# A change to a kernel

A Trainium2 kernel in raw Bass. Each change is traced through the code before it is run; then its result is given, and at the end why.

## The inputs

From the reference program:

~~~python
kernel_name = 'mk_gps_d1_gnn_r8_508ab7'
~~~

The reference program's inputs, by name, type and shape:

~~~text
x: float32 [1250, 1024]
src: int32 [20000]
dst: int32 [20000]
L0_gnn_W: float32 [1024, 1024]
L0_gnn_b: float32 [1024]
L0_mix_Wq: float32 [1024, 1024]
L0_mix_bq: float32 [1024]
L0_mix_Wk: float32 [1024, 1024]
L0_mix_bk: float32 [1024]
L0_mix_Wv: float32 [1024, 1024]
L0_mix_bv: float32 [1024]
L0_mix_Wo: float32 [1024, 1024]
L0_mix_bo: float32 [1024]
L0_mix_orf: float32 [256, 64]
L0_ffn_gate_w: float32 [8, 1024]
L0_ffn_gate_b: float32 [8]
L0_ffn_expert_w: float32 [8, 1024, 1024]
L0_ffn_expert_b: float32 [8, 1024]
~~~

## The kernel

This version passes the check below. Parts that the changes do not touch are left out, as marked.

~~~python
from contextlib import ExitStack
import concourse.bass as bass
from concourse import mybir
P = 128
N, D = 1250, 1024
TT = -(-N // P)
NP = TT * P
LAST = N - (TT - 1) * P
KT = D // P
CW = 512
NC = D // CW
H, DK, M = 16, 64, 256
MH = M // P
E = 8
EDGES = 20000
PAIR = 2 * P
PAIRS = -(-EDGES // PAIR) + 1
MAXT = (2 * N + 2 * (P - 1)) // P + 1 + 2 * (E - 2) + 1
CHUNKS = ((0, 512), (512, 512), (1024, NP - 1024))
EPS_LN = 1e-5
# ... lines 21 to 33 left out
ds = bass.ds
RMAX = bass.bass_isa.ReduceOp.max
def gps_layer(nc, x, dst_pairs, src_cols, dst_cols, wg, bg, wq, bq, wk, bk, wv, bv, wo, bo, orf,
# ... lines 37 to 39 left out
    y1 = nc.dram_tensor("y1_scratch", [NC, TT, P, CW], F32, kind="Internal").ap()
    ctx = ExitStack()
    with ctx:
        def sem(name):
            return ctx.enter_context(nc.semaphore(name))
        def keep(name, shape, dt, where=ctx):
            return where.enter_context(nc.sbuf_tensor(name, shape, dt))
        ident = keep("ident", [P, P], F32)
# ... lines 48 to 53 left out
        varx = keep("varx", [P, TT], F32)
        rstd = keep("rstd", [P, TT], F32)
        mhalf = keep("mhalf", [P, TT], F32)
        deg = keep("deg", [P, TT], F32)
        biasT = keep("biasT", [P, 3, KT], F32)
        PB = ctx.enter_context(nc.psum_tensor("PB", [P, 8 * 512], F32))
        s0 = ExitStack()
        xn = keep("xn", [P, TT, D], F32, s0)
        s0.close()
        s0 = ExitStack()
        attnT = keep("attnT", [P, KT, NP], F32, s0)
        s0.close()
        s0 = ExitStack()
        xg = keep("xg", [P, NC, CW], F32, s0)
        s1 = ExitStack()
# ... lines 69 to 78 stand in the diff
        s1.close()
        s0.close()
        slot0 = keep("slot0", [P, D * TT], F32)
        pa = ExitStack()
        xh = keep("xh", [P, KT, NP], F32R, pa)
        xl = keep("xl", [P, KT, NP], F32R, pa)
        hw = keep("hw", [P, 3, 2, KT, P], F32R, pa)
        hraw = keep("hraw", [P, KT, P], F32, pa)
        tk = keep("tk", [P, 2, NP], F32R, pa)
        sk = keep("sk", [P, 2, NP], F32R, pa)
        qphi = keep("qphi", [P, MH, NP], F32, pa)
# ... lines 90 to 101 left out
        s1 = ExitStack()
        axT = keep("axT", [P, KT, NP], F32, s1)
        s1.close()
        x2 = keep("x2", [P, TT, D], F32)
# ... lines 106 to 130 left out
        junk = keep("junk", [P, D], F32, pg)
        dscr = keep("dscr", [P, P], F32, pg)
        scaled = keep("scaled", [P, NP], F32, pg)
        pg.close()
        pr = ExitStack()
        wh = keep("wh", [P, 2, KT, CW], F32R, pr)
        wl = keep("wl", [P, 2, KT, CW], F32R, pr)
        raw = keep("raw", [P, 4, CW], F32, pr)
# ... lines 139 to 149 stand in the diff
        pc.close()
        mwh0 = keep("mwh0", [P, KT, D], F32R)
        pw = ExitStack()
        mraw = [keep(f"mraw{i}", [P, KT, D], F32, pw) for i in range(2)]
        pw.close()
        mwl0 = keep("mwl0", [P, KT, D], F32R)
        mwl1 = keep("mwl1", [P, KT, D], F32R)
# ... lines 157 to 159 left out
        ybuf = keep("ybuf", [P, NC, CW], F32)
        ebb = keep("ebb", [P, D], F32)
        stats = keep("stats", [P, TT, NC, 6], F32)
        aggr = keep("aggr", [P, TT, 2], F32)
        lg = keep("lg", [P, TT, E], F32)
        mx = keep("mx", [P, TT, 8], F32)
        ix = keep("ix", [P, TT, 8], U32)
# ... lines 167 to 172 left out
        oneh = keep("oneh", [P, 2, TT, E], F32)
        both = keep("both", [P, TT, E], F32)
        upper = keep("upper", [P, P], F32)
        thr = keep("thr", [P, E, TT], F32)
        over = keep("over", [P, E, TT], F32)
        cnt = keep("cnt", [P, 4, E], F32)
        tot = keep("tot", [P, TT, E], F32)
        carry = keep("carry", [P, TT, E], F32)
        cnti = keep("cnti", [1, 4, E], I32)
# ... lines 182 to 184 left out
        posa = keep("posa", [P, 2 * TT], F32)
        posr = keep("posr", [P, 2 * TT], F32)
        nums = keep("nums", [P, P], F32)
# ... lines 188 to 193 stand in the diff
        s_x = [sem(f"s_x{t}") for t in range(TT)]
        s_bias = [sem(f"s_bias{i}") for i in range(10)]
        s_const = sem("s_const")
        s_apart = {e.engine: sem(f"s_apart{n}") for n, e in enumerate((nc.scalar, nc.gpsimd, nc.tensor))}
        s_cst2 = sem("s_cst2")
        s_dchain = sem("s_dchain")
# ... lines 200 to 219 left out
        class Rows:
            def __init__(self, name, chunks):
# ... lines 222 to 224 left out
                self.wready = sem(f"{name}_wready")
                self.high = sem(f"{name}_high")
                self.low = sem(f"{name}_low")
                self.done = sem(f"{name}_done")
                self.free = sem(f"{name}_free")
        rg, ro = Rows("rg", NC), Rows("ro", NC)
# ... lines 231 to 233 left out
        o_y = [sem(f"o_y{i}") for i in range(2)]
# ... lines 235 to 260 left out
        s_stats = sem("s_stats")
        s_mean = sem("s_mean")
        s_rstd2 = sem("s_rstd2")
        s_xhat = sem("s_xhat")
        x2t_done = sem("x2t_done")
        x2t_evac = sem("x2t_evac")
        x2n_stored = [sem(f"x2n_stored{i}") for i in range(2)]
        lg_done = sem("lg_done")
        s_gd = sem("s_gd")
        s_ge = sem("s_ge")
        s_route_const = sem("s_route_const")
        s_both = sem("s_both")
        ranks_done = sem("ranks_done")
        s_cnti = sem("s_cnti")
# ... lines 275 to 284 left out
        mw_raw = [sem(f"mw_raw{k}") for k in range(KT)]
# ... lines 286 to 316 left out
        def graph_over(eng):
            eng.wait_ge(y_ready, START + NC * TT)
            eng.wait_ge(rg.high, NC * TT + 2)
            eng.wait_ge(rg.low, NC * TT + 1)
# ... lines 321 to 325 left out
        def _(sp):
# ... lines 327 to 334 left out
            for i, b in enumerate((bk, bv, bq)):
                sp.dma_start(biasT[:, i, :], b).then_inc(s_bias[i], 16)
            def load_weights(r, w):
                for i in range(4):
                    sp.dma_start(raw[:, i, :], w[i // KT, i % KT]).then_inc(r.raw[i], 16)
                with sp.Fori(1, r.chunks * KT // 4) as g:
                    for i in range(4):
                        sp.wait_ge(r.wready, 4 * g - 3 + i)
                        s = 4 * g + i
                        sp.dma_start(raw[:, i, :], w.rearrange("c k p n -> (c k) p n")[ds(s, 1)].rearrange("a p n -> (a p) n")).then_inc(r.raw[i], 16)
# ... lines 345 to 347 left out
            sp.dma_start(bgb[:, :], bg.broadcast_to([P, D])).then_inc(s_bias[3], 16)
            sp.dma_start(bob[:, :], bo.broadcast_to([P, D])).then_inc(s_bias[4], 16)
            for c in range(NC):
                def load_x(t, i):
                    sp.dma_start(xrow[:, i, :], x[ds(P * t, P), c * CW:(c + 1) * CW]).then_inc(g_x[i], 16)
                def store_y(t, i):
                    sp.wait_ge(y_ready, START + TT * c + t + 1)
                    sp.dma_start(y1[c, ds(t, 1)].rearrange("a p n -> (a p) n"), yrow[:, i, :]).then_inc(g_out[i], 16)
                for i in range(2):
                    load_x(i, i)
                if c == 0:
                    load_weights(rg, wg)
                with sp.Fori(0, TT // 2 - 1) as g:
# ... lines 361 to 366 left out
            sp.dma_start(qf[:, 0:M], orf).then_inc(a_orf, 16)
            with sp.Fori(0, KT) as j:
                for i, w in enumerate((wk, wv, wq)):
# ... lines 370 to 404 stand in the diff
                    sp.wait_ge(y_copied[c], T + 3)
                    sp.dma_start(slot_y[ds(T * P, P), c * CW:(c + 1) * CW],
                                 ybuf[:, c, :]).then_inc((z_stored if last else y_stored)[c], 16)
            def expert(e, par, last):
                more, begin = tiles(sp, e)
                with sp.Fori(0, more) as i:
                    store_tile(tile_of(begin + i), e, last)
                T = tile_of(begin + more)
                if not (isinstance(e, int) and e >= E - 2):
                    sp.wait_ge(prod_done, T + 1)
                    load_expert(e + 2, par)
                store_tile(T, e, last)
                if not last:
                    load_bias(e + 1)
            sp.wait_ge(slots_filled, 16 * -(-MAXT * P // NP))
            sp.wait_ge(s_cnti, 1)
            experts(sp, expert)
            for t in range(TT):
                n = LAST if t == TT - 1 else P
                sp.wait_ge(comb_b, t + 1)
                sp.dma_start(out[t * P:t * P + n, :], x2[0:n, t, :]).then_inc(s_out, 16)
            sp.wait_ge(s_out, 16 * TT)
        @block.gpsimd
        def _(pool):
            g = nc.gpsimd
            g.memset(ident[:, :], 0.0).then_inc(s_const, 1)
# ... lines 431 to 447 left out
            g.memset(mhalf[:, :], -0.5).then_inc(s_cst2, 1)
# ... lines 449 to 452 left out
            for r in (rg, ro):
                pool.sem_inc(r.free, 2)
# ... lines 455 to 465 left out
            with pool.Fori(0, TT) as b:
                pool.wait_ge(at_evac, b + 3)
                pool.wait_ge(s_pchain, b + 1)
                g.tensor_tensor(degacc[:, :], degacc[:, :], AT[:, ds(b, 1), :].rearrange("p a n -> p (a n)"), ALU.add).then_inc(s_pchain, 1)
            pool.wait_ge(s_pchain, TT + 1)
            pool.wait_ge(ln_a, 3 * TT)
            g.tensor_scalar(varx[:, :], ssq[:, :], 1.0 / D, EPS_LN, ALU.mult, ALU.add).then_inc(s_degacc, 1)
            pool.wait_ge(s_degacc, 1)
            g.tensor_tensor(rstd[:, :], varx[:, :], mhalf[:, :], ALU.pow).then_inc(s_rstd, 1)
            pool.wait_ge(s_degcol, TT)
            g.tensor_tensor(dis[:, :], deg[:, :], mhalf[:, :], ALU.pow).then_inc(s_dis, 1)
            pool.wait_ge(s_dis, 1)
            g.memset(degacc[:, :], 0.0).then_inc(s_pchain, 1)
            for t in range(TT):
# ... lines 480 to 482 left out
                g.tensor_tensor(degacc[:, :], degacc[:, :], scaled[:, :], ALU.add).then_inc(s_pchain, 1)
            def split_weights(r):
                pool.wait_ge(r.wready, KT)
                for k in range(KT):
                    split_slab(r, 1, k)
            def split_slab(r, c, k):
                cp = c % 2 if isinstance(c, int) else c & 1
                pool.wait_ge(r.raw[k % 4], 16 * (2 * c + k // 4 + 1))
                g.tensor_copy(wh[:, ds(cp, 1), k, :].rearrange("p a n -> p (a n)"), raw[:, k % 4, :]).then_inc(r.whigh, 1)
                pool.wait_ge(r.whigh, KT * c + k + 1)
                g.tensor_tensor(wl[:, ds(cp, 1), k, :].rearrange("p a n -> p (a n)"), raw[:, k % 4, :],
                                wh[:, ds(cp, 1), k, :].rearrange("p a n -> p (a n)").bitcast(F32), ALU.subtract).then_inc(r.wready, 1)
# ... lines 495 to 503 left out
            g.tensor_tensor(orfl[:, :], qf[:, 0:M], orfh[:, :].bitcast(F32), ALU.subtract).then_inc(a_cst, 1)
            def split_head(j, i):
# ... lines 506 to 510 left out
                g.tensor_tensor(hw[:, i, 1], hraw[:, :, :], hw[:, i, 0].bitcast(F32), ALU.subtract).then_inc(a_w, 1)
            for i in range(3):
                split_head(0, i)
            with pool.Fori(0, KT - 1) as j:
                for i in range(3):
# ... lines 516 to 525 stand in the diff
                   allow_small_or_imprecise_dtypes=True).then_inc(s_route_const, 1)
            g.iota(token[:, :], [[P, TT]], base=0, channel_multiplier=1,
                   allow_small_or_imprecise_dtypes=True).then_inc(s_route_const, 1)
            g.memset(upper[:, :], 1.0).then_inc(s_route_const, 1)
            g.iota(nums[:, :], [[1, P]], base=0, channel_multiplier=0,
                   allow_small_or_imprecise_dtypes=True).then_inc(s_route_const, 1)
            g.iota(starts[:, :], [[P, MAXT]], base=0, channel_multiplier=0,
                   allow_small_or_imprecise_dtypes=True).then_inc(s_route_const, 1)
# ... lines 534 to 543 stand in the diff
                    apart(pool)
                    g.tensor_copy(here[:, c:c + 1], slots[:, ds(T, 1)]).then_inc(here_ready, 1)
                    pool.wait_ge(here_ready, 2 * T + c + 1)
# ... lines 547 to 551 left out
            for i in range(2):
                pool.wait_ge(x2n_stored[i], 16 * NC * TT // 2)
# ... lines 554 to 565 left out
            def gather_results(t, i, at, done):
                n = LAST if t == TT - 1 else P
                g.indirect_dma_start(gathered[0:n, at, :], None, slot_y[:, :],
                                     bass.IndirectOffsetOnAxis(ap=pos[0:n, i, t:t + 1], axis=0)).then_inc(done, 16)
# ... lines 570 to 580 left out
        def _(act):
            a = nc.scalar
            for b in range(TT):
# ... lines 584 to 587 left out
                a.mul(negmean[:, b:b + 1], sums[:, b:b + 1], -1.0 / D).then_inc(ln_a, 1)
# ... lines 589 to 593 left out
                a.activation(AT[:, b, :], PB[:, s:s + NP], ACT.Copy).then_inc(at_evac, 1)
            with act.Fori(0, KT // 2) as j2:
                for p in range(2):
                    j = 2 * j2
# ... lines 598 to 617 stand in the diff
            for i in range(2 * TT):
                t, k0 = i // 2, 4 * (i % 2)
                act.wait_ge(xt_done, i + 1)
                if i == 0:
                    graph_over(act)
                a.activation(xh[:, k0:k0 + 4, t * P:(t + 1) * P],
                             bank(i % 4).rearrange("p (k n) -> p k n", k=4), ACT.Copy).then_inc(xt_high, 1)
            act.wait_ge(a_cst, 4)
            act.wait_ge(s_bias[0], 16)
            act.wait_ge(s_bias[1], 16)
            act.wait_ge(s_bias[2], 16)
            act.wait_ge(xt_low, 2 * TT)
            def project(j, i, wi):
# ... lines 631 to 643 left out
                a.activation(sk[64:128, 1, c0:c0 + n], sqf[64:128, 0:n], ACT.Copy).then_inc(s_hi, 1)
# ... lines 645 to 671 left out
                    for i in range(3):
                        project(j + 1, i, 0)
            for i in range(3):
# ... lines 675 to 695 stand in the diff
                act.wait_ge(mt_trans, START + 2 * T + h + 1)
                if not isinstance(T, int):
                    apart(act)
                a.activation(mth[:, 4 * h:4 * h + 4, :], bank(4 + h).rearrange("p (k n) -> p k n", k=4),
                             ACT.Copy).then_inc(mt_high, 1)
            def expert(e, par, last):
                more, begin = tiles(act, e)
                with act.Fori(0, more) as i:
                    for h in range(2):
                        prepare(begin + i + 1, h)
                for h in range(2):
                    prepare(begin + more + 1, h)
                    if not last:
                        for k in range(4 * h, 4 * h + 4):
                            high(e + 1, k, 1 - par)
# ... lines 711 to 715 left out
        def _(dve):
            v = nc.vector
            chain = [0]
            def link(ins):
                chain[0] += 1
                ins.then_inc(s_dchain, 1)
                dve.wait_ge(s_dchain, chain[0])
# ... lines 723 to 746 left out
            with dve.Fori(0, TT) as b:
# ... lines 748 to 750 left out
                with dve.Fori(0, count) as i:
                    at = nc.s_assert_within(first + i, 0, PAIRS - 1, skip_runtime_bounds_check_because="first + count is at most PAIRS")
# ... lines 753 to 767 left out
            for t in range(TT):
                v.tensor_scalar(xn[:, t, :], xn[:, t, :], negmean[:, t:t + 1], rstd[:, t:t + 1], ALU.add,
# ... lines 770 to 772 left out
            with dve.Fori(0, KT // 2) as j2:
# ... lines 774 to 779 left out
            dve.wait_ge(s_ad, 1)
            for t in range(TT):
                dve.wait_ge(s_adcol, t)
# ... lines 783 to 810 stand in the diff
                dve.wait_ge(y_ready, START + T)
                v.scalar_tensor_tensor(out=u1[:, :], in0=bgb[:, ds(c * CW, CW)], scalar=adis[:, ds(t, 1)],
                                       in1=bank(6 + p), op0=ALU.mult, op1=ALU.add).then_inc(rg.free, 1)
                dve.wait_ge(rg.free, T + 3)
                v.scalar_tensor_tensor(out=u2[:, :], in0=u1[:, :], scalar=dis[:, ds(t, 1)],
                                       in1=xrow[:, p, :], op0=ALU.mult, op1=ALU.add).then_inc(g_c, 1)
                dve.wait_ge(g_c, START + T + 1)
                dve.wait_ge(g_out[p], START + 16 * (TT // 2 * c + g))
                v.tensor_tensor(yrow[:, p, :], u2[:, :], bob[:, ds(c * CW, CW)], ALU.add).then_inc(y_ready, 1)
            dve.wait_ge(s_bias[3], 16)
            dve.wait_ge(s_bias[4], 16)
            rows(rg, axT, finish_graph)
            for i in range(2 * TT):
                t, k0 = i // 2, 4 * (i % 2)
# ... lines 825 to 827 left out
                v.tensor_tensor(xl[:, k0:k0 + 4, t * P:(t + 1) * P], bank(i % 4).rearrange("p (k n) -> p k n", k=4),
                                xh[:, k0:k0 + 4, t * P:(t + 1) * P].bitcast(F32), ALU.subtract).then_inc(xt_low, 1)
            dve.wait_ge(a_cst, 4)
            def stack(j, i):
# ... lines 832 to 838 left out
                v.tensor_tensor(tk[0:64, 1, c0:c0 + n], qf[64:128, 0:n], tk[64:128, 1, c0:c0 + n].bitcast(F32),
                                ALU.subtract).then_inc(t_done, 1)
                dve.wait_ge(s_hi, 6 * j + i + 1)
                v.tensor_tensor(sk[64:128, 0, c0:c0 + n], sqf[0:64, 0:n], sk[0:64, 0, c0:c0 + n].bitcast(F32), ALU.subtract)
                v.tensor_tensor(sk[0:64, 1, c0:c0 + n], sqf[64:128, 0:n], sk[64:128, 1, c0:c0 + n].bitcast(F32),
                                ALU.subtract).then_inc(s_done, 1)
            def pair(j, last):
# ... lines 846 to 850 left out
                for h in range(2):
                    for i in range(TT // 2):
                        dve.wait_ge(exp_done, 2 + 22 * j + 5 * h + i + 1)
                        v.tensor_scalar(kphi[:, 2 * i:2 * i + 2, :], kphi[:, 2 * i:2 * i + 2, :], EPS_PHI, None,
                                        ALU.add).then_inc(kph_ready, 1)
# ... lines 856 to 861 left out
                for h in range(2):
                    for i in range(6):
                        c0, n = CHUNKS[i // 2]
                        dve.wait_ge(exp_done, 2 + 22 * j + 10 + 6 * h + i + 1)
                        v.tensor_scalar(qphi[:, i % 2, c0:c0 + n], qphi[:, i % 2, c0:c0 + n], EPS_PHI, None,
                                        ALU.add).then_inc(qph_ready, 1)
# ... lines 868 to 877 left out
                for i, (t0, nt) in enumerate(((0, 3), (3, 3), (6, 2), (8, 2))):
# ... lines 879 to 881 left out
                    v.tensor_copy(attnT[:, ds(j, 1), t0 * P:(t0 + nt) * P].rearrange("p a n -> p (a n)"),
# ... lines 883 to 888 left out
            def finish_residual(c, t, p, T, g):
                dve.wait_ge(o_y[p], 16 * (TT // 2 * c + g + 1))
                half = x2[:, ds(t, 1), ds(c * CW, CW)].rearrange("p a n -> p (a n)")
                v.tensor_tensor(half, bank(6 + p), yrow[:, p, :], ALU.add).then_inc(ro.free, 1)
# ... lines 893 to 926 stand in the diff
            link(v.tensor_copy(ixf[:, :, :], ix[:, :, :]))
            one, two = (ixf[:, :, i:i + 1].rearrange("p t a -> p (t a)") for i in range(2))
            v.tensor_tensor(ab[:, 0, :], one, two, ALU.min).then_inc(s_dchain, 1)
            v.tensor_tensor(ab[:, 1, :], one, two, ALU.max).then_inc(s_dchain, 1)
            chain[0] += 2
            dve.wait_ge(s_dchain, chain[0])
            dve.wait_ge(s_route_const, 7)
            v.tensor_tensor(oneh[:, 0], iota8[:, :, :], spread(ab[:, 0, :]), ALU.is_equal).then_inc(s_dchain, 1)
            v.tensor_tensor(oneh[:, 1], iota8[:, :, :], spread(ab[:, 1, :]), ALU.is_equal).then_inc(s_dchain, 1)
            chain[0] += 2
            dve.wait_ge(s_dchain, chain[0])
            v.tensor_tensor(both[:, :, :], oneh[:, 0], oneh[:, 1], ALU.add).then_inc(s_both, 1)
            dve.wait_ge(ranks_done, 1)
            rank = bank(0, TT * E).rearrange("p (t e) -> p t e", t=TT)
# ... lines 941 to 974 left out
            def prepare(T, h):
                dve.wait_ge(mt_high, 2 * T + h + 1)
                v.tensor_tensor(mtl[:, 4 * h:4 * h + 4, :], bank(4 + h).rearrange("p (k n) -> p k n", k=4),
                                mth[:, 4 * h:4 * h + 4, :].bitcast(F32), ALU.subtract).then_inc(mt_low, 1)
            def copy_out(T, e, i, begin, last):
                for c in range(NC):
# ... lines 981 to 987 left out
                    v.tensor_tensor(ybuf[:, c, :], PB[:, ds((T & 1) * D + c * CW, CW)], ebb[:, c * CW:(c + 1) * CW],
                                    ALU.add).then_inc(y_copied[c], 1)
            def expert(e, par, last):
# ... lines 991 to 995 left out
                for h in range(2):
                    prepare(begin + more + 1, h)
                    if not last:
                        for k in range(4 * h, 4 * h + 4):
                            dve.wait_ge(mw_high, KT * (e + 1) + k + 1)
                            v.tensor_tensor(mwl[1 - par][:, k, :], mraw[1 - par][:, k, :],
                                            mwh[1 - par][:, k, :].bitcast(F32), ALU.subtract).then_inc(mw_ready, 1)
# ... lines 1003 to 1019 left out
            def combine(t, i, at, done):
                n = LAST if t == TT - 1 else P
                v.scalar_tensor_tensor(out=x2[0:n, t, :], in0=gathered[0:n, at, :], scalar=gab[0:n, 0, i, t:t + 1],
                                       in1=x2[0:n, t, :], op0=ALU.mult, op1=ALU.add).then_inc(done, 1)
# ... lines 1024 to 1031 left out
        def _(pe):
            mm = nc.tensor.matmul
# ... lines 1034 to 1061 left out
            for c0, n in CHUNKS:
                ins = mm(PB[:, c0:c0 + n], ones[:, :], degacc[:, c0:c0 + n], start=True, stop=True)
            ins.then_inc(s_deg, 1)
            with pe.Fori(0, KT // 2) as j2:
                for s in range(2):
# ... lines 1067 to 1069 left out
                    for c0, n in CHUNKS:
                        for t in range(TT):
                            ins = mm(PB[:, 1536 * s + c0:1536 * s + c0 + n], xs[:, s, t, :], AT[:, t, c0:c0 + n],
                                     start=(t == 0), stop=(t == TT - 1))
                    ins.then_inc(ax_done, 1)
            pe.wait_ge(s_pchain, 3 * TT + 2)
            pe.wait_ge(ax_evac, KT + 2)
# ... lines 1077 to 1098 stand in the diff
                if i >= 4:
                    pe.wait_ge(xt_low, i - 3)
                for q in range(4):
                    k = 4 * (i % 2) + q
                    ins = nc.tensor.transpose(bank(i % 4)[:, q * P:(q + 1) * P], xn[:, t, k * P:(k + 1) * P], ident[:, :])
# ... lines 1104 to 1122 left out
            def pair(j, last):
# ... lines 1124 to 1131 left out
                def key_features(h, i):
                    f = 5 * h + i
                    pe.wait_ge(exp_done, 22 * j + f + 1)
                    for q in range(2):
                        at = slice((2 * i + q) * P, (2 * i + q + 1) * P)
# ... lines 1137 to 1151 left out
                def query_features(h, i):
# ... lines 1153 to 1160 left out
                    mm(bank(3 + f % 2, n), negr[:, m], sk[:, h, c0:c0 + n], start=False, stop=True).then_inc(phi_done, 1)
# ... lines 1162 to 1193 left out
                def turn(i):
                    t0, nt = ((0, 3), (3, 3), (6, 2), (8, 2))[i]
                    pe.wait_ge(aux_evac, 12 * j + 8 + i + 1)
                    for q in range(nt):
                        ins = nc.tensor.transpose(bank(6 + i % 2)[:, q * P:(q + 1) * P], att[:, t0 + q, :], ident[:, :])
# ... lines 1199 to 1202 left out
                else:
                    def turns(i):
                        for q in range(2 * i, min(2 * i + 2, 4)):
                            turn(q)
# ... lines 1207 to 1231 stand in the diff
            for b, left in ((0, upper), (1, ones)):
                mm(bank(b, (TT - 1) * E), left[:, :], both[:, whole, :].rearrange("p t e -> p (t e)"), start=True, stop=True)
                ins = mm(bank(b)[:, rest * E:TT * E], left[0:LAST, :], both[0:LAST, rest, :], start=True, stop=True)
            ins.then_inc(ranks_done, 1)
            pe.wait_ge(slot_hot, 3)
            for i in range(2 * TT):
                n = LAST if i % TT == TT - 1 else P
                ins = mm(bank(2, MAXT), hotr[0:n, i, :], hott[0:n, i, :], start=(i == 0), stop=(i == 2 * TT - 1))
            ins.then_inc(slots_done, 1)
            def transposes(T, h):
                pe.wait_ge(xg_ready[h], 16 * (T + 1))
                if not isinstance(T, int):
# ... lines 1244 to 1275 left out
def kernel(**inputs):
# ... lines 1277 to 1287 left out
    src = np.pad(a["src"], (0, slots - EDGES), constant_values=-1)
# ... lines 1289 to 1317 left out
~~~

## The check

Each version is built for the chip and then run in the instruction-level simulator with its race detector on. The run must end, and the outputs must be finite and agree with the reference within bounds. A version can fail by a data race, a semaphore race, a deadlock, NaN or inf, wrong values, a read of memory that it has not written, or a refusal by the build. The simulator fills memory that was never written with NaN and refuses most reads of bytes that still belong to an earlier tile.

## Change 1, to the kernel above

~~~diff
--- before.py
+++ after.py
@@ -69,10 +69,6 @@
         mwh1 = keep("mwh1", [P, KT, D], F32R, s1)
         s1.close()
         s1 = ExitStack()
-        xhat = keep("xhat", [P, 2, D], F32, s1)
-        x2T = keep("x2T", [P, 2, KT, P], F32, s1)
-        gw = keep("gw", [P, KT, E], F32, s1)
-        gb = keep("gb", [P, E], F32, s1)
         hotr = keep("hotr", [P, 2 * TT, P], F32, s1)
         hota = keep("hota", [P, 2 * TT, MAXT], F32, s1)
         hott = keep("hott", [P, 2 * TT, MAXT], F32, s1)
@@ -139,11 +135,15 @@
         sth = keep("sth", [P, 2, KT, P], F32R, pr)
         stl = keep("stl", [P, 2, KT, P], F32R, pr)
         yrow = keep("yrow", [P, 2, CW], F32, pr)
-        xrow = keep("xrow", [P, 2, CW], F32, pr)
-        bgb = keep("bgb", [P, D], F32, pr)
-        bob = keep("bob", [P, D], F32, pr)
-        u1 = keep("u1", [P, CW], F32, pr)
-        u2 = keep("u2", [P, CW], F32, pr)
+        pb = ExitStack()
+        xrow = keep("xrow", [P, 2, CW], F32, pb)
+        bgb = keep("bgb", [P, D], F32, pb)
+        bob = keep("bob", [P, D], F32, pb)
+        u1 = keep("u1", [P, CW], F32, pb)
+        u2 = keep("u2", [P, CW], F32, pb)
+        pb.close()
+        xhat = keep("xhat", [P, 2, D], F32, pr)
+        x2T = keep("x2T", [P, 2, KT, P], F32, pr)
         pr.close()
         pc = ExitStack()
         gathered = keep("gathered", [P, 2 * KT, D], F32, pc)
@@ -188,6 +188,8 @@
         starts = keep("starts", [P, MAXT], F32)
         slots = keep("slots", [P, MAXT], I32)
         here = keep("here", [P, NC], I32)
+        gw = keep("gw", [P, KT, E], F32)
+        gb = keep("gb", [P, E], F32)
         def bank(b, n=CW):
             return PB[:, 512 * b:512 * b + n]
         s_edges = [sem(f"s_edges{i}") for i in range(3)]
@@ -370,35 +372,49 @@
                     sp.wait_ge(a_w, START + 3 * j + i)
                     sp.dma_start(hraw[:, :, :], w[ds(j, 1)].rearrange("a p k n -> (a p) k n")).then_inc(a_raw, 16)
             attention_over(sp)
-            for c in range(NC):
-                for i in range(2):
-                    if c:
-                        sp.wait_ge(ro.free, TT * c + 1 + i)
-                    sp.dma_start(yrow[:, i, :], y1[c, i]).then_inc(o_y[i], 16)
-                if c == 0:
-                    load_weights(ro, wo)
-                with sp.Fori(1, TT // 2) as g:
-                    for i in range(2):
-                        sp.wait_ge(ro.free, TT * c + 2 * g + 1 + i)
-                        sp.dma_start(yrow[:, i, :], y1[c, ds(2 * g + i, 1)].rearrange("a p n -> (a p) n")).then_inc(o_y[i], 16)
-            sp.wait_ge(ro.low, NC * TT + 1)
-            sp.wait_ge(ro.high, NC * TT + 2)
-            sp.wait_ge(ro.free, NC * TT + 2)
             sp.dma_start(gw[:, :, :], gate_w).then_inc(s_bias[5], 16)
             sp.dma_start(gb[:, :], gate_b.broadcast_to([P, E])).then_inc(s_bias[6], 16)
+            for i in range(2):
+                sp.dma_start(yrow[:, i, :], y1[0, i]).then_inc(o_y[i], 16)
+            load_weights(ro, wo)
+            with sp.Fori(1, TT // 2) as g:
+                for i in range(2):
+                    sp.wait_ge(ro.free, 2 * g + 1 + i)
+                    sp.dma_start(yrow[:, i, :], y1[0, ds(2 * g + i, 1)].rearrange("a p n -> (a p) n")).then_inc(o_y[i], 16)
+            def load_slab(e, par, k):
+                src = expert_w[e, k] if isinstance(e, int) else expert_w[ds(e, 1), k].rearrange("a p n -> (a p) n")
+                sp.dma_start(mraw[par][:, k, :], src).then_inc(mw_raw[k], 16)
             def load_expert(e, par):
                 for k in range(KT):
-                    src = expert_w[e, k] if isinstance(e, int) else expert_w[ds(e, 1), k].rearrange("a p n -> (a p) n")
-                    sp.dma_start(mraw[par][:, k, :], src).then_inc(mw_raw[k], 16)
+                    load_slab(e, par, k)
             def load_bias(e):
                 sp.dma_start(ebb[:, :], expert_b[ds(e, 1)].broadcast_to([P, D])).then_inc(eb_ready, 16)
-            load_expert(0, 0)
-            load_bias(0)
-            for t in range(TT):
+            def store_x2n(t):
                 sp.wait_ge(s_xhat, t + 1)
                 for c in range(NC):
                     sp.dma_start(x2n_half[c][t * P:(t + 1) * P, :],
                                  xhat[:, t % 2, c * CW:(c + 1) * CW]).then_inc(x2n_stored[t % 2], 16)
+            for t in range(TT):
+                sp.wait_ge(ro.free, TT + t + 1)
+                sp.dma_start(yrow[:, t % 2, :], y1[1, t]).then_inc(o_y[t % 2], 16)
+                if t == 1:
+                    sp.wait_ge(ro.done, TT)
+                    for k in range(KT // 2):
+                        load_slab(0, 0, k)
+                if t >= 3:
+                    store_x2n(t - 3)
+            load_bias(0)
+            sp.wait_ge(ro.done, NC * TT)
+            for k in range(KT // 2, KT):
+                load_slab(0, 0, k)
+            for t in range(TT - 3, TT):
+                store_x2n(t)
+            sp.wait_ge(ro.low, NC * TT)
+            sp.wait_ge(ro.high, NC * TT)
+            sp.wait_ge(ro.free, NC * TT + 2)
+            sp.wait_ge(x2t_done, 2 * TT)
+            for i in range(2):
+                sp.wait_ge(x2n_stored[i], 16 * NC * TT // 2)
             load_expert(1, 1)
             def store_tile(T, e, last):
                 for c in range(NC):
@@ -516,10 +532,6 @@
                     split_head(j + 1, i)
             attention_over(pool)
             split_weights(ro)
-            pool.wait_ge(s_mean, TT)
-            g.tensor_scalar(varx[:, :], aggr[:, :, 1:2].rearrange("p t a -> p (t a)"), EPS_LN, None, ALU.add).then_inc(s_rstd2, 1)
-            pool.wait_ge(s_rstd2, 1)
-            g.tensor_tensor(rstd[:, :], varx[:, :], mhalf[:, :], ALU.pow).then_inc(s_rstd2, 1)
             g.iota(iota8[:, :, :], [[0, TT], [1, E]], base=0, channel_multiplier=0,
                    allow_small_or_imprecise_dtypes=True).then_inc(s_route_const, 1)
             g.iota(thr[:, :, :], [[0, E], [P, TT]], base=P, channel_multiplier=0,
@@ -534,10 +546,19 @@
             pool.wait_ge(s_route_const, 6)
             g.affine_select(out=upper[:, :], in_=upper[:, :], compare_op=ALU.is_gt, fill=0.0, base=0,
                             pattern=[[1, P]], channel_multiplier=-1).then_inc(s_route_const, 1)
-            for k in range(KT):
+            def low(k):
                 pool.wait_ge(mw_high, k + 1)
                 g.tensor_tensor(mwl0[:, k, :], mraw[0][:, k, :], mwh0[:, k, :].bitcast(F32),
                                 ALU.subtract).then_inc(mw_ready, 1)
+            for t in range(TT):
+                pool.wait_ge(s_mean, t + 1)
+                g.tensor_scalar(varx[:, t:t + 1], aggr[:, t, 1:2], EPS_LN, None, ALU.add).then_inc(s_rstd2, 1)
+                pool.wait_ge(s_rstd2, 2 * t + 1)
+                g.tensor_tensor(rstd[:, t:t + 1], varx[:, t:t + 1], mhalf[:, t:t + 1], ALU.pow).then_inc(s_rstd2, 1)
+                if TT - 1 > t >= TT - 5:
+                    low(t - (TT - 5))
+            for k in range(KT // 2, KT):
+                low(k)
             def gather_tile(T):
                 for c in range(NC):
                     pool.wait_ge(mt_trans, START + 2 * T - 1 + c if c else START + 2 * T - 1)
@@ -598,20 +619,26 @@
                     act.wait_ge(ax_done, j + p + 1)
                     a.activation(axT[:, ds(j + p, 1), :].rearrange("p a n -> p (a n)"), PB[:, 1536 * p:1536 * p + NP],
                                  ACT.Copy).then_inc(ax_evac, 1)
-            def highs(r, src):
-                a.activation(sth[:, 0], src[:, :, 0:P], ACT.Copy).then_inc(r.high, 1)
+            def high_tile(r, src, p, at):
+                a.activation(sth[:, p], src[:, :, at], ACT.Copy).then_inc(r.high, 1)
+            def high_start(r, src):
+                high_tile(r, src, 0, slice(0, P))
                 for k in range(KT):
                     act.wait_ge(r.raw[k % 4], 16 * (k // 4 + 1))
                     a.activation(wh[:, 0, k, :], raw[:, k % 4, :], ACT.Copy).then_inc(r.whigh, 1)
-                a.activation(sth[:, 1], src[:, :, P:2 * P], ACT.Copy).then_inc(r.high, 1)
+                high_tile(r, src, 1, slice(P, 2 * P))
+            def high_pass(r, src, c):
+                with act.Fori(0, TT // 2 - 1) as g:
+                    for p in range(2):
+                        act.wait_ge(r.done, TT * c + 2 * g + p + 1)
+                        high_tile(r, src, p, ds(P * (2 * g + 2 + p), P))
+                for p in range(2):
+                    act.wait_ge(r.done, TT * c + TT - 1 + p)
+                    high_tile(r, src, p, slice(p * P, (p + 1) * P))
+            def highs(r, src):
+                high_start(r, src)
                 with act.Fori(0, r.chunks) as c:
-                    with act.Fori(0, TT // 2 - 1) as g:
-                        for p in range(2):
-                            act.wait_ge(r.done, TT * c + 2 * g + p + 1)
-                            a.activation(sth[:, p], src[:, :, ds(P * (2 * g + 2 + p), P)], ACT.Copy).then_inc(r.high, 1)
-                    for p in range(2):
-                        act.wait_ge(r.done, TT * c + TT - 1 + p)
-                        a.activation(sth[:, p], src[:, :, p * P:(p + 1) * P], ACT.Copy).then_inc(r.high, 1)
+                    high_pass(r, src, c)
             act.wait_ge(ax_evac, KT + 2)
             act.wait_ge(s_adcol, TT)
             highs(rg, axT)
@@ -675,21 +702,33 @@
                 project(0, i, 0)
             pairs(act, pair)
             attention_over(act)
-            highs(ro, attnT)
+            high_start(ro, attnT)
+            high_pass(ro, attnT, 0)
             def high(e, k, par):
                 act.wait_ge(mw_raw[k], 16 * (e + 1))
                 if not isinstance(e, int):
                     apart(act)
                 a.activation(mwh[par][:, k, :], mraw[par][:, k, :], ACT.Copy).then_inc(mw_high, 1)
-            for i in range(2 * TT):
-                t, k0 = i // 2, 4 * (i % 2)
-                act.wait_ge(x2t_done, i + 1)
+            def x2_turned(t):
+                for h in range(2):
+                    act.wait_ge(x2t_done, 2 * t + h + 1)
+                    if t >= 2:
+                        act.wait_ge(lg_done, t - 1)
+                    a.activation(x2T[:, t % 2, 4 * h:4 * h + 4, :],
+                                 bank((2 * t + h) % 4).rearrange("p (k n) -> p k n", k=4), ACT.Copy).then_inc(x2t_evac, 1)
+            for t in range(TT):
+                if t < TT - 2:
+                    act.wait_ge(ro.done, TT + t + 1)
+                    high_tile(ro, attnT, t % 2, slice(P * (t + 2), P * (t + 3)))
                 if t >= 2:
-                    act.wait_ge(lg_done, t - 1)
-                a.activation(x2T[:, t % 2, k0:k0 + 4, :],
-                             bank(i % 4).rearrange("p (k n) -> p k n", k=4), ACT.Copy).then_inc(x2t_evac, 1)
-                if i % 2 and t >= TT - KT:
-                    high(0, t - (TT - KT), 0)
+                    x2_turned(t - 2)
+                if TT - 1 > t >= TT - 5:
+                    high(0, t - (TT - 5), 0)
+            x2_turned(TT - 2)
+            for k in range(KT // 2, KT):
+                high(0, k, 0)
+                if k == KT // 2 + 1:
+                    x2_turned(TT - 1)
             act.wait_ge(s_gd, 1)
             a.activation(gd[:, 1, :], gd[:, 0, :], ACT.Exp).then_inc(s_ge, 1)
             def prepare(T, h):
@@ -783,28 +822,32 @@
                 v.tensor_tensor_reduce(out=dscr[:, :], in0=PB[:, t * P:(t + 1) * P], in1=ident[:, :], scale=1.0,
                                        scalar=0.0, op0=ALU.mult, op1=ALU.add,
                                        accum_out=adis[:, t:t + 1]).then_inc(s_adcol, 1)
-            def rows(r, src, finish):
-                def lows(T, p, at):
-                    dve.wait_ge(r.high, T + 1)
-                    v.tensor_tensor(stl[:, p], src[:, :, at], sth[:, p].bitcast(F32), ALU.subtract).then_inc(r.low, 1)
-                lows(0, 0, slice(0, P))
+            def lows(r, src, T, p, at):
+                dve.wait_ge(r.high, T + 1)
+                v.tensor_tensor(stl[:, p], src[:, :, at], sth[:, p].bitcast(F32), ALU.subtract).then_inc(r.low, 1)
+            def first_slabs(r):
                 for k in range(KT):
                     dve.wait_ge(r.whigh, k + 1)
                     v.tensor_tensor(wl[:, 0, k, :], raw[:, k % 4, :], wh[:, 0, k, :].bitcast(F32),
                                     ALU.subtract).then_inc(r.wready, 1)
+            def row_pass(r, src, finish, c):
+                with dve.Fori(0, TT // 2 - 1) as g:
+                    for p in range(2):
+                        T = TT * c + 2 * g + p
+                        lows(r, src, T + 1, (p + 1) % 2, ds(P * (2 * g + p + 1), P))
+                        dve.wait_ge(r.done, T + 1)
+                        finish(c, 2 * g + p, p, T, g)
+                for p in range(2):
+                    t = TT - 2 + p
+                    T = TT * c + t
+                    lows(r, src, T + 1, (p + 1) % 2, slice((TT - 1) * P, NP) if p == 0 else slice(0, P))
+                    dve.wait_ge(r.done, T + 1)
+                    finish(c, t, p, T, TT // 2 - 1)
+            def rows(r, src, finish):
+                lows(r, src, 0, 0, slice(0, P))
+                first_slabs(r)
                 with dve.Fori(0, r.chunks) as c:
-                    with dve.Fori(0, TT // 2 - 1) as g:
-                        for p in range(2):
-                            T = TT * c + 2 * g + p
-                            lows(T + 1, (p + 1) % 2, ds(P * (2 * g + p + 1), P))
-                            dve.wait_ge(r.done, T + 1)
-                            finish(c, 2 * g + p, p, T, g)
-                    for p in range(2):
-                        t = TT - 2 + p
-                        T = TT * c + t
-                        lows(T + 1, (p + 1) % 2, slice((TT - 1) * P, NP) if p == 0 else slice(0, P))
-                        dve.wait_ge(r.done, T + 1)
-                        finish(c, t, p, T, TT // 2 - 1)
+                    row_pass(r, src, finish, c)
             def finish_graph(c, t, p, T, g):
                 dve.wait_ge(g_x[p], 16 * (TT // 2 * c + g + 1))
                 dve.wait_ge(g_c, START + T)
@@ -893,34 +936,42 @@
                 dve.wait_ge(ro.free, T + 3)
                 v.bn_stats(stats[:, ds(t, 1), ds(c, 1), :].rearrange("p t c s -> p (t c s)"), half).then_inc(s_stats, 1)
             attention_over(dve)
-            rows(ro, attnT, finish_residual)
-            dve.wait_ge(ro.free, NC * TT + 2)
-            dve.wait_ge(s_stats, NC * TT)
-            for t in range(TT):
-                v.bn_aggr(aggr[:, t, :], stats[:, t, :, :]).then_inc(s_mean, 1)
-            dve.wait_ge(s_mean, TT)
-            dve.wait_ge(s_rstd2, 2)
-            dve.wait_ge(ro.high, NC * TT + 2)
-            dve.wait_ge(ro.low, NC * TT + 1)
-            for t in range(TT):
+            lows(ro, attnT, 0, 0, slice(0, P))
+            first_slabs(ro)
+            row_pass(ro, attnT, finish_residual, 0)
+            def normalize(t):
+                dve.wait_ge(s_rstd2, 2 * t + 2)
                 if t >= 2:
                     dve.wait_ge(x2t_done, 2 * (t - 1))
                     dve.wait_ge(x2n_stored[t % 2], 16 * NC * (t // 2))
                 v.tensor_scalar(xhat[:, t % 2, :], x2[:, t, :], aggr[:, t, 0:1], rstd[:, t:t + 1], ALU.subtract,
                                 ALU.mult).then_inc(s_xhat, 1)
+            def choose(t):
+                dve.wait_ge(lg_done, t + 1)
+                link(v.tensor_tensor(lg[:, t, :], bank(5)[:, t * E:(t + 1) * E], gb[:, :], ALU.add))
+                link(v.max(mx[:, t, :], lg[:, t, :]))
+                link(v.max_index(ix[:, t, :], mx[:, t, :], lg[:, t, :]))
+            dve.wait_ge(s_bias[6], 16)
+            for t in range(TT):
+                p = t % 2
+                if t < TT - 1:
+                    lows(ro, attnT, TT + t + 1, 1 - p, slice(P * (t + 1), P * (t + 2)))
+                dve.wait_ge(ro.done, TT + t + 1)
+                dve.wait_ge(o_y[p], 16 * (TT // 2 + t // 2 + 1))
+                v.tensor_tensor(x2[:, t, CW:D], bank(6 + p), yrow[:, p, :], ALU.add).then_inc(ro.free, 1)
+                dve.wait_ge(ro.free, TT + t + 3)
+                v.bn_stats(stats[:, t, 1, :], x2[:, t, CW:D]).then_inc(s_stats, 1)
+                dve.wait_ge(s_stats, TT + t + 1)
+                v.bn_aggr(aggr[:, t, :], stats[:, t, :, :]).then_inc(s_mean, 1)
+                if t >= 1:
+                    normalize(t - 1)
+                if t >= 4:
+                    choose(t - 4)
+            normalize(TT - 1)
+            for t in range(TT - 4, TT):
+                choose(t)
             def spread(col):
                 return col.rearrange("p (t a) -> p t a", a=1).broadcast_to([P, TT, E])
-            dve.wait_ge(s_bias[6], 16)
-            dve.wait_ge(lg_done, TT)
-            link(v.tensor_tensor(lg[:, :, :], bank(6, TT * E).rearrange("p (t e) -> p t e", t=TT),
-                                 gb[:, :].rearrange("p (a e) -> p a e", a=1).broadcast_to([P, TT, E]), ALU.add))
-            for t in range(TT):
-                v.max(mx[:, t, :], lg[:, t, :]).then_inc(s_dchain, 1)
-            chain[0] += TT
-            for t in range(TT):
-                dve.wait_ge(s_dchain, chain[0] - TT + t + 1)
-                v.max_index(ix[:, t, :], mx[:, t, :], lg[:, t, :]).then_inc(s_dchain, 1)
-            chain[0] += TT
             dve.wait_ge(s_dchain, chain[0])
             v.tensor_tensor(gd[:, 0, :], mx[:, :, 1:2].rearrange("p t a -> p (t a)"),
                             mx[:, :, 0:1].rearrange("p t a -> p (t a)"), ALU.subtract).then_inc(s_gd, 1)
@@ -1077,22 +1128,23 @@
             for c0, n in CHUNKS:
                 ins = mm(PB[:, c0:c0 + n], ones[:, :], degacc[:, c0:c0 + n], start=True, stop=True)
             ins.then_inc(s_ad, 1)
+            def row_tile(r, c, cp, T, p):
+                pe.wait_ge(r.low, T + 1)
+                pe.wait_ge(r.free, T + 1)
+                for k in range(KT):
+                    pe.wait_ge(r.wready, KT * c + k + 1)
+                    high = wh[:, ds(cp, 1), k, :].rearrange("p a n -> p (a n)")
+                    lowr = wl[:, ds(cp, 1), k, :].rearrange("p a n -> p (a n)")
+                    mm(bank(6 + p), sth[:, p, k, :], high, start=(k == 0), stop=False)
+                    mm(bank(6 + p), sth[:, p, k, :], lowr, start=False, stop=False)
+                    ins = mm(bank(6 + p), stl[:, p, k, :], high, start=False, stop=(k == KT - 1))
+                ins.then_inc(r.done, 1)
             def rows(r):
                 with pe.Fori(0, r.chunks) as c:
                     cp = c & 1
                     with pe.Fori(0, TT // 2) as g:
                         for p in range(2):
-                            T = TT * c + 2 * g + p
-                            pe.wait_ge(r.low, T + 1)
-                            pe.wait_ge(r.free, T + 1)
-                            for k in range(KT):
-                                pe.wait_ge(r.wready, KT * c + k + 1)
-                                high = wh[:, ds(cp, 1), k, :].rearrange("p a n -> p (a n)")
-                                lowr = wl[:, ds(cp, 1), k, :].rearrange("p a n -> p (a n)")
-                                mm(bank(6 + p), sth[:, p, k, :], high, start=(k == 0), stop=False)
-                                mm(bank(6 + p), sth[:, p, k, :], lowr, start=False, stop=False)
-                                ins = mm(bank(6 + p), stl[:, p, k, :], high, start=False, stop=(k == KT - 1))
-                            ins.then_inc(r.done, 1)
+                            row_tile(r, c, cp, TT * c + 2 * g + p, p)
             rows(rg)
             for i in range(2 * TT):
                 t = i // 2
@@ -1207,25 +1259,34 @@
                     project(j + 1, 0, turns)
             project(0, 0)
             pairs(pe, pair)
-            rows(ro)
+            with pe.Fori(0, TT // 2) as g:
+                for p in range(2):
+                    row_tile(ro, 0, 0, 2 * g + p, p)
             def logits(t):
                 pe.wait_ge(x2t_evac, 2 * t + 2)
                 for k in range(KT):
-                    ins = mm(bank(6)[:, t * E:(t + 1) * E], x2T[:, t % 2, k, :], gw[:, k, :], start=(k == 0), stop=(k == KT - 1))
+                    ins = mm(bank(5)[:, t * E:(t + 1) * E], x2T[:, t % 2, k, :], gw[:, k, :], start=(k == 0), stop=(k == KT - 1))
                 ins.then_inc(lg_done, 1)
-            pe.wait_ge(ro.free, NC * TT + 2)
+            def turn_x2(t):
+                pe.wait_ge(s_xhat, t + 1)
+                for h in range(2):
+                    if t >= 2:
+                        pe.wait_ge(x2t_evac, 2 * t + h - 3)
+                    for q in range(4):
+                        k = 4 * h + q
+                        ins = nc.tensor.transpose(bank((2 * t + h) % 4)[:, q * P:(q + 1) * P], xhat[:, t % 2, k * P:(k + 1) * P], ident[:, :])
+                    ins.then_inc(x2t_done, 1)
             pe.wait_ge(s_bias[5], 16)
-            for i in range(2 * TT):
-                t = i // 2
-                pe.wait_ge(s_xhat, t + 1)
-                if i >= 4:
-                    pe.wait_ge(x2t_evac, i - 3)
-                for q in range(4):
-                    k = 4 * (i % 2) + q
-                    ins = nc.tensor.transpose(bank(i % 4)[:, q * P:(q + 1) * P], xhat[:, t % 2, k * P:(k + 1) * P], ident[:, :])
-                ins.then_inc(x2t_done, 1)
-                if i % 2 and t >= 1:
-                    logits(t - 1)
+            for t in range(TT):
+                row_tile(ro, 1, 1, TT + t, t % 2)
+                if t >= 2:
+                    turn_x2(t - 2)
+                if t >= 3:
+                    logits(t - 3)
+            logits(TT - 3)
+            turn_x2(TT - 2)
+            logits(TT - 2)
+            turn_x2(TT - 1)
             logits(TT - 1)
             pe.wait_ge(s_both, 1)
             whole, rest = slice(0, TT - 1), TT - 1
~~~

### Trace

1. Hunks in order.
 - SBUF: `xhat`, `x2T`, `gw`, `gb` leave the slot region; `xhat`, `x2T` go into `pr` over the closed `pb` group; `gw`, `gb` become permanent.
 - SP: gate loads come early. The second `ro` pass is unrolled, with expert 0 slabs and `x2n` stores inside. Waits gate `load_expert(1, 1)`.
 - Pool: per-tile `varx`/`rstd` on `s_rstd2`, with `low(k)` interleaved.
 - ACT: `highs` is split; `high_tile`, `x2_turned`, `high(0, k, 0)` are interleaved.
 - DVE: `rows` is split; per-tile add, stats, aggregation, `normalize`, `choose`; logits are read from bank 5.
 - PE: `row_tile`, `turn_x2` (banks 0-3), `logits` (bank 5 instead of 6).

2. SBUF offsets from the base of `pr`, in KiB: wh 0-32, wl 32-64, raw 64-72, sth 72-80, stl 80-88, yrow 88-92, xhat 92-100, x2T 100-108. The `pb` group is 4+4+4+2+2 = 16, the same as xhat plus x2T. Its members serve only the `rg` rows, which end before attention. Permanent growth is 256+32 bytes, small.

3. Does expert 0 overwrite live weights? mwh0 is 0-32, with slabs 0-3 over wh[:,0] and 4-7 over wh[:,1]. mraw0 and mwl0 are 32-64, with the same halves of wl. Slabs 0-3 load after `sp.wait_ge(ro.done, TT)`, when pass 0 has finished reading half 0. Slabs 4-7 load after `ro.done` 20. ACT's `high` waits on `mw_raw[k]`, so the mwh0 writes follow. Closed.

4. Does `load_expert(1, 1)` (mraw1, 64-96) hit anything live? Highs: 2 in `high_start`, 10 in pass 0, 8 in pass 1 = 20. Lows: 1+10+9 = 20. Free: 2+20 = 22. These match the waits. The first 4 KiB of xhat are covered by `x2t_done` 20 and by `x2n_stored` at 160 each (5 tiles times 2 DMAs times 16). The raw readers precede `ro.done` 20 through `wready`. Closed.

5. What follows mwl1 at 96? Lines 157-159 are left out, so the placement of mth, mtl and ybuf cannot be fully formed. The visible `mth`/`mtl` writes wait on `mt_trans`, which PE issues after its logits and after gathers that wait on `x2n_stored`. No fault can be shown there.

6. Slot region: hotr, hota and hott overlap attnT. The last attnT reads are `high_tile` of T=19 and `lows` of T=19. The latter waits for `r.high` 20, and DVE then waits for `ro.done` 20, which PE raises after waiting for `ro.low` 20, so later DVE writes are behind both. Closed.

7. yrow reuse: for t=0, `ro.free` >= 11 means 2 plus nine finishes, so tile 8 is finished and slot 0 is free. For t=9 the value is 20, so T=17 is finished. The DVE wait `TT // 2 + t // 2 + 1` is 6 loads for t=0 and 10 for t=9. Correct.

8. Statistics: for t=0, `s_stats` 11 follows `bn_stats`, then `bn_aggr` raises `s_mean` to 1. Pool waits for that, then raises `s_rstd2` to 1 and 2; `normalize(0)` waits for 2. For t=9: `s_mean` 10, then `s_rstd2` 19 and 20. xhat slot reuse at t=2 waits for `x2t_done` 2 and `x2n_stored[0]` 32. Correct.

9. Deadlock? DVE trip 6 runs `normalize(5)`, needing rstd(5), which Pool produces before `low(0)`. Pool's `low(0)` needs ACT `high(0,0)` in ACT trip 5, after `x2_turned(3)`. That needs PE `turn_x2(3)`, hence `normalize(3)` from DVE trip 4. At the tail, `normalize(9)` needs `x2n_stored[1]` 128, which `store_x2n(7)` supplies after `ro.done` 20. `logits(8)` needs `x2t_evac` 18 from `x2_turned(8)`, placed before the highs. `x2_turned(9)` needs `x2t_done` from `turn_x2(9)`. No cycle.

10. Transpose banks: `turn_x2(2)` half 0 reuses bank 0 and waits for `x2t_evac` 1; half 1 waits for 2. Each prior tenant has been evacuated. Closed.

11. Bank 5. PE writes it by `mm(bank(5)[:, t * E:(t + 1) * E], ...)`; DVE reads it by `link(v.tensor_tensor(lg[:, t, :], bank(5)[:, t * E:(t + 1) * E], gb[:, :], ALU.add))` after `dve.wait_ge(lg_done, t + 1)`. The old code read only after `lg_done` TT, with all the logits finished. Is `choose(u)` now ordered against `logits(u+1)`?

12. Take u=0. DVE reaches `choose(0)` in trip 4, after `normalize(3)`, and waits for `lg_done` 1. PE issues `logits(0)` in trip 3 and `logits(1)` in trip 4. Before `logits(1)`, PE waits for `ro.low` 15, `ro.free` 15 (finish of T=12), `s_xhat` 3 (`normalize(2)`, DVE trip 3) and `x2t_evac` 4 (ACT). None follows `choose(0)`. In the other direction `choose(0)` waits only for `lg_done` 1, plus `ro.done` 15, which precedes `logits(1)`. The pair is unordered.

13. Could a later wait save `logits(2)`? PE trip 5 needs `s_xhat` 4, raised by `normalize(3)`, directly before `choose(0)` on DVE. It too is unordered with the read. `s_dchain`, which `choose` raises, is awaited by no printed PE line. ACT's evacuation waits on `x2t_done` and `lg_done`, never on `choose`. At the tail, `choose(6)` with `lg_done` 7 faces `logits(7)` to `logits(9)` in the same way.

14. The columns differ, 0-7 against 8-15, but both accesses cover the same 128 partitions of one 2 KiB bank. The Trainium skill's PSUM page says a TensorE write and a VectorE read in one bank and quadrant collide even at disjoint columns, and that the guard must be by bank and quadrant. Finished values are not disturbed by `start=True`, which clears only bits, so this is a conflict and not a wrong sum.

15. Weighing: memory reuse, counts and progress hold where printed. The one defect found is the missing order between DVE's per-tile reads of bank 5 and PE's later logit writes to it. It depends on bank conflicts being judged by ordering or on the two actually overlapping; the check names such conflicts as races. The forecast is a data race on PSUM bank 5.

Verdict before the run: it fails with a data race (chance of passing: 23 in 100).

### Result

The version failed with a data race.

~~~text
PsumBankConflict: PSUM bank conflict (core 0): DVE READ(PB) and the earlier PE WRITE(PB) both use PSUM bank 5, partitions 0-31, and nothing orders them: the earlier instruction is PE instruction #5096 and engine DVE is only synchronized with PE instructions through #5080.
Prior Instruction I-6576 :  PE Matmult out=[dt.float32@PB_set+2568:[[4096, 128], [1, 8]]] in=[dt.float32@gw_set+56:[[64, 128], [1, 8]], dt.float32@x2T_set+1920:[[2048, 128], [1, 128]]] start_tensor_calc=False stop_tensor_calc=True tile_size=(128, 128) tile_position=(0, 0)  update:S[lg_done]++1
Current Instruction I-3631 : DVE TensorTensor wait:S[lg_done]>=1 out=[dt.float32@lg_set:[[80, 128], [1, 8]]] in=[dt.float32@PB_set+2560:[[4096, 128], [1, 8]], dt.float32@gb_set:[[8, 128], [1, 8]]] op=AluOpType.add  update:S[s_dchain]++1
~~~

## Trying a fix

Step 12 found it: DVE's add in `choose(0)`, reading PB+2560 after `lg_done` 1, and PE's closing matmul of `logits(1)`, writing PB+2568, share bank 5 unordered. The repair needs DVE's read to release PE's next logits; step 13's remaining tiles need the same.

~~~diff
--- before.py
+++ after.py
@@ -269,4 +269,5 @@
         x2n_stored = [sem(f"x2n_stored{i}") for i in range(2)]
         lg_done = sem("lg_done")
+        lg_read = sem("lg_read")
         s_gd = sem("s_gd")
         s_ge = sem("s_ge")
@@ -949,5 +950,6 @@
             def choose(t):
                 dve.wait_ge(lg_done, t + 1)
-                link(v.tensor_tensor(lg[:, t, :], bank(5)[:, t * E:(t + 1) * E], gb[:, :], ALU.add))
+                v.tensor_tensor(lg[:, t, :], bank(5)[:, t * E:(t + 1) * E], gb[:, :], ALU.add).then_inc(lg_read, 1)
+                dve.wait_ge(lg_read, t + 1)
                 link(v.max(mx[:, t, :], lg[:, t, :]))
                 link(v.max_index(ix[:, t, :], mx[:, t, :], lg[:, t, :]))
@@ -1265,4 +1267,6 @@
             def logits(t):
                 pe.wait_ge(x2t_evac, 2 * t + 2)
+                if t >= 1:
+                    pe.wait_ge(lg_read, t)
                 for k in range(KT):
                     ins = mm(bank(5)[:, t * E:(t + 1) * E], x2T[:, t % 2, k, :], gw[:, k, :], start=(k == 0), stop=(k == KT - 1))
~~~

Each `logits(t)` now follows the read in `choose(t - 1)`, and DVE's own wait keeps `v.max` behind the add that writes `lg[:, t, :]`, as `link` did. No cycle appears: PE's trip t waits on DVE's trip t, whose inputs come from earlier logits and turns; at the tail `normalize(9)` needs only `turn_x2(7)` and earlier work. Remaining risks are one more semaphore and a hidden fault, such as the left-out placements near `ebb`. The order itself looks sound. Chance of passing: 79 in 100.

The patched version passed the check.

The run confirms that ordering the bank 5 accesses clears the conflict, that the added semaphore fits and that no hidden fault shows; a chip run was not made. The patch cures the fault. `logits(t)` may no longer run ahead of the bias add in `choose(t - 1)`, an overlap that one shared bank cannot allow; the rest of the change stays. "Each `logits(t)`" leaves out `logits(0)`, which has no earlier read. No other printed place needs the mend.

## Why change 1 failed

Two engines that use one PSUM bank and quadrant must be ordered even at disjoint columns: the message applies this rule, and the Trainium skill's PSUM page states it. Before the change `dve.wait_ge(lg_done, TT)` put the only read after the last logit matmul.

A run on a chip could go wrong when the accesses overlap: that page measures error 1004 and mostly wrong read data for such collisions. This kernel on a chip: not run.

The trace in hindsight. The forecast of the trace was right, with the reported cause. Step 12 decided it, with the right counts, and step 14 supplied the disjoint-column rule. One clause of step 15 goes too far: the check as printed names a data race, not PSUM bank conflicts; that such a conflict is counted as one is shown by the result. Step 5 rested on left-out lines for the placement after `mwl1`, and step 6 on unseen writes of `hotr`, `hota` and `hott`. The patched version leaves those places unchanged and passes, which settles both doubts for the simulator, along with the memory reuse and progress checks of steps 3, 4 and 9. The later pairs of step 13, such as `choose(0)` with `logits(2)`, are not named by the message; they are likely conflicts by the same rule, and the waits on `lg_read` order them too.

To carry over. When a batched PSUM read becomes a per-tile read, check by bank and quadrant that each later tile's matmul goes to another bank or quadrant, or that it and the read are ordered by a wait on one side or the other; disjoint columns and a wait on the current tile's matmul do not order the two engines.
